# Causal multi-head attention, output projection and a normalised feed-forward block

A Trainium2 kernel in raw Bass, and a series of changes to it. Each change is traced through the code, then its result is given.

`attention` works through 16 pairs of heads, each split into 8 query blocks and 40 slots, by a static list `ORDER` that every engine walks in the same sequence. The tensor engine writes row-maximum chunks and small transposes into ring banks, scores into lane banks and weighted sums into Z banks; the scalar engine takes exponentials, GpSimd the low halves of the probabilities, and the vector engine the maxima and the division by the softmax sum. Counting semaphores such as `ring_ready`, `lane_read`, `slot_used` and `z_done` order the engines, and the thresholds count ring, lane, slot and block entries of `ORDER`. `feed_forward` then runs 8 blocks of 512 tokens, with `xs`, `base` and `res` in two slots chosen by the block's parity. There, semaphores that open at `START` let the first iterations pass.

## The inputs

The reference program's inputs, by name, type and shape:

~~~text
L0_attn_resid: float32 [2, 2048, 256]
L0_attn_W_Q: float32 [256, 16, 64]
L0_attn_W_K: float32 [256, 16, 64]
L0_attn_W_V: float32 [256, 16, 64]
L0_attn_W_out: float32 [64, 16, 256]
L0_attn_b_out: float32 [256]
L0_ffn_ln_gamma: float32 [256]
L0_ffn_ln_beta: float32 [256]
L0_ffn_fc1_q: int32 [256, 1024]
L0_ffn_fc1_scales: float32 [2, 1024]
L0_ffn_fc1_bias: float32 [1024]
L0_ffn_fc2_q: int32 [1024, 256]
L0_ffn_fc2_scales: float32 [8, 256]
L0_ffn_fc2_bias: float32 [256]
~~~

## The kernel

This version passes the check below. Parts that the changes do not touch are left out, as marked.

~~~python
from contextlib import ExitStack
import concourse.bass as bass
from concourse import mybir
F32 = mybir.dt.float32
F32R = mybir.dt.float32r
BF16 = mybir.dt.bfloat16
F16 = mybir.dt.float16
I32 = mybir.dt.int32
ALU = mybir.AluOpType
ACT = mybir.ActivationFunctionType
AX = mybir.AxisListType
P = 128
B, S, D = 2, 2048, 256
H, C = 16, 64
F, G = 1024, 128
DT = D // P
FT = F // P
PAIRS = H // 2
UNITS = B * PAIRS
ST = S // P
QB = 512
NQ = S // QB
NBLK = 2 * NQ
TPB = QB // P
VW = 2 * C + 1
VS = VW + 1
VZ = C + 1
START = 1
LAG = 3
NP = 5
NEG = -1.0e30
TINY = 2.0 ** -60
EXPONENT = 0x7F800000
EPS = 1e-5
SCALE = C ** -0.5
SCORE = 16.0
SHIFT = 5.545177444479562 * SCORE
TOKB = B * NQ
def block_of(n):
    return n % 2, n // 2
SLOTS = [(n, s) for n in range(NBLK) for s in range(2 * (block_of(n)[1] + 1))]
SLOT0 = [min(i for i, (m, _) in enumerate(SLOTS) if m == n) for n in range(NBLK)]
SLOTN = [max(i for i, (m, _) in enumerate(SLOTS) if m == n) for n in range(NBLK)]
NSLOT = len(SLOTS)
def chunks_of(n):
    q = block_of(n)[1]
    return [("chunk", n, t, c) for c in range(q + 1) for t in range(TPB)]
def chunk_width(n, t, c):
    return QB if c < block_of(n)[1] else P * (t + 1)
def slot_tiles(n, s):
    first = TPB * block_of(n)[1]
    keys = (2 * s, 2 * s + 1) if 2 * s < first else (first, first + 3) if 2 * s == first else (first + 1, first + 2)
    return [(i, k, max(0, k - first)) for i, k in enumerate(keys)]
def slot_cols(n, s):
    (_, _, f), (_, _, g) = slot_tiles(n, s)
    return slice(P * f, 2 * QB - P * g)
def tile_col(u, f, t):
    return P * t if u == 0 else QB + P * (t - f)
def last_slot_tile(n, t):
    return max((n, s, i) for m, s in SLOTS if m == n for i, _, f in slot_tiles(n, s) if f <= t)
GROUP_LIST = [("q", 0), ("q", 1), ("q", 2), ("k", 0), ("k", 1), ("k", 2), ("q", 3), ("k", 3)]
GROUPS = len(GROUP_LIST)
EARLY, LATE = {27: 0, 29: 1, 31: 2, 34: 3, 36: 4, 38: 5}, {0: 6, 1: 7}
V_STEPS = [7, 11, 16, 19]
FIRST_MAXIMA, TAIL_MAXIMA = {37: 3, 38: 3, 39: 3}, [2, 2, 1]
AHEAD_SLOTS, TAIL_SCORES = 2, [0, 1, 3]
DVE_SHARE = 0.80
AHEAD_BLOCKS = 2
MAXES = 4
Z_BANKS = 2
RINGS = 3
LANES = 3
FIRST_W = 2
PEAKS = 1 + 3 * PAIRS + 1
X_PEAK = [0, PEAKS - 1]
W_STEPS = {12: 2, 16: 3, 20: 4, 24: 5, 28: 6, 32: 7}
X_PEAK_STEPS = [4, 8, 12, 16]
X_SPLIT_STEPS = [4, 10, 14, 22]
def step_base(i):
    pe = 0.43 * sum(TPB - f for _, _, f in slot_tiles(*SLOTS[i])) / TPB
# ... lines 81 to 91 left out
def chunk_cost(x):
    return 0.08 + 0.00105 * chunk_width(*x[1:])
# ... lines 94 to 103 left out
def spread_chunks():
    steps = [[] for _ in SLOTS]
    waiting = [x for n in range(NBLK) for x in chunks_of(n) if x not in first_maxima()]
    credit = 0.0
    time = [step_base(i)[0] for i in range(NSLOT)]
    for i in range(NSLOT):
        need = max([sum(chunk_cost(x) for x in waiting if x[1] <= n) * time[i] / sum(time[i:SLOT0[n] - 2])
                    for n in range(1, NBLK) if SLOT0[n] - 2 > i] + [0.0])
        credit = min(credit, 0.3) + DVE_SHARE * time[i] - step_base(i)[1]
        done = 0.0
        while waiting and waiting[0][1] <= SLOTS[i][0] + AHEAD_BLOCKS:
            cost = chunk_cost(waiting[0])
            if done + cost / 2 > max(need, credit):
# ... lines 117 to 127 left out
SPREAD = spread_chunks()
# ... lines 129 to 147 left out
def pair_order(m):
    more = m < UNITS - 1
    def step(work, ring):
        out = []
        for k, x in enumerate(work):
            out += [x] + ring[-(-len(ring) * k // len(work)):-(-len(ring) * (k + 1) // len(work))]
        return out
# ... lines 155 to 157 left out
    for i in range(NSLOT):
        ring = [(x[0], m, *x[1:]) for kind in ("turn", "chunk") for x in SPREAD[i] if x[0] == kind]
        ring += [("group", m, LATE[i])] if i in LATE else []
        if more:
            ring += [("group", m + 1, EARLY[i])] if i in EARLY else []
            k = FIRST_MAXIMA.get(i, 0)
            ring, first = ring + first[:k], first[k:]
            ring += [("values", m + 1, V_STEPS.index(i))] if i in V_STEPS else []
        work = [("scores", m, i, 0), ("scores", m, i, 1)] if i >= AHEAD_SLOTS else []
        work += [("products", m, i - LAG, 0), ("products", m, i - LAG, 1)] if i >= LAG else []
        order += step(work, ring) if work else ring
        if i - LAG in SLOTN:
            order.append(("outputs", m, SLOTN.index(i - LAG)))
        order += side[i]
        order += [("out", m, block_of(n)[1]) for n in range(1, NBLK, 2) if SLOTN[n] + LAG + 3 == i]
    ahead = [("scores", m + 1, i, u) for i in range(AHEAD_SLOTS) for u in range(2)] if more else []
    for k, i in enumerate(range(NSLOT - LAG, NSLOT)):
        order += [("products", m, i, 0), ("products", m, i, 1)]
        if i in SLOTN:
            order.append(("outputs", m, SLOTN.index(i)))
# ... lines 178 to 196 left out
ORDER = first_order() + [x for m in range(UNITS) for x in pair_order(m)]
# ... lines 198 to 200 left out
RING_AT = places(("chunk", "turn", "values", "group", "peaks", "scales"))
LANE_AT = places(("scores", "out"))
def peaks_before(at):
    seen = ORDER[:ORDER.index(at)]
    return sum((x[0] in ("w_peak", "x_peak")) + (x[0] == "x_peak" and x[3] == NQ - 1) for x in seen)
def lane_place(what, m, i, u=0):
    return LANE_AT[(what, m, i, u) if what == "scores" else (what, m, i)]
def attention(nc, shared, early_in, xT, wqkv, zT_dram, wout):
    with ExitStack() as ctx:
        def sb(name, shape, dt=F32):
            return ctx.enter_context(nc.sbuf_tensor(name, shape, dt))
        def sem(name):
            return ctx.enter_context(nc.semaphore(name))
# ... lines 214 to 227 left out
        w_raw_rest = sb("w_raw_rest", [P, PAIRS - FIRST_W, DT, 3 * P])
        w_hi = sb("w_hi", [P, PAIRS, DT, 3 * P], F16)
        w_lo = sb("w_lo", [P, PAIRS, DT, 3 * P], F16)
        v = sb("v", [P, 2, ST, 2, VS], F16)
        p_full = sb("p_full", [P, NP, 2 * QB])
        p_hi = sb("p_hi", [P, NP, 2 * QB], F16)
        p_lo = sb("p_lo", [P, NP, 2 * QB], F16)
        row_max = sb("row_max", [P, MAXES, TPB, NQ])
        neg_max = sb("neg_max", [P, 2, TPB])
        z_rcp = sb("z_rcp", [P, 2, TPB])
        z_pair = sb("z_pair", [P, ST, 2, C])
        z_T = sb("z_T", [P, NQ, QB])
        x_peak = sb("x_peak", [P, NQ])
        peak = sb("peak", [P, PEAKS])
        top = sb("top", [PEAKS, 1])
        top_diag = sb("top_diag", [PEAKS, PEAKS])
        bound = sb("bound", [P, PEAKS])
        power = sb("power", [P, PEAKS], I32)
        scale = sb("scale", [P, PEAKS], I32)
# ... lines 247 to 249 left out
        psum = ctx.enter_context(nc.psum_tensor("psum", [P, 8, QB], F32))
        LANE, RING, Z = 0, LANES, LANES + RINGS
# ... lines 252 to 257 left out
        w_hi_done, w_split = sem("w_hi_done"), sem("w_split")
        hi_ready = sem("hi_ready")
        copied = [sem("copied0"), sem("copied1")]
        v_hi_ready, v_ready = sem("v_hi_ready"), sem("v_ready")
        lane_ready, lane_read = sem("lane_ready"), sem("lane_read")
        ring_ready, ring_read = sem("ring_ready"), sem("ring_read")
        neg_ready = sem("neg_ready")
        probs_split = sem("probs_split")
        slot_used = sem("slot_used")
        rcp_ready = sem("rcp_ready")
        z_done = sem("z_done")
        z_stored = sem("z_stored")
        block = ctx.enter_context(nc.Block())
        SHIFT_ROWS = 6
        CONSTS = 13
        def reach(eng, semaphore, value):
            if value > 0:
                eng.wait_ge(semaphore, value)
        def w_raw(p):
            return w_raw_first[:, p, :, :] if p < FIRST_W else w_raw_rest[:, p - FIRST_W, :, :]
        def lane_bank(a):
            return psum[:, LANE + a % LANES, :]
        def z_bank(at):
            return psum[:, Z + at % Z_BANKS, 0:TPB * VZ].rearrange("p (t w) -> p t w", t=TPB)
        @block.sync
        def _(sp):
            def load_w(p0, p1):
                dst = w_raw_rest if p0 else w_raw_first
                sp.dma_start(dst[:, :, :, :], wqkv[p0:p1, :, :, :].rearrange("g p d n -> p g d n")
                             ).then_inc(w_loaded[int(p0 > 0)], 16)
            def load_x(b, u):
                if b:
                    sp.wait_ge(x_split, NQ)
                sp.dma_start(x_raw[:, u, :, :],
                             xT[b:b + 1, :, :, QB * u:QB * u + QB].rearrange("b p d s -> (b p) d s")).then_inc(x_loaded[u], 16)
            def copy_group(m, g):
                kind, u = GROUP_LIST[g]
                cols = slice(QB * u, QB * u + QB)
                at = m * GROUPS + g
                reach(sp, copied[at % 2], 32 * (at // 2))
                for h in range(2):
                    sp.sem_inc(passed, 1)
                    sp.wait_ge(hi_ready, at * 2 + h + 1)
                    sp.sem_inc(passed, 1)
                    src, other = slice(C * h, C * h + C), slice(C - C * h, 2 * C - C * h)
                    a = (qa if kind == "q" else ka)[src, h, cols]
                    dst = qb[src, h, cols] if kind == "q" else ka[other, h, cols]
                    sp.dma_start(dst, a).then_inc(copied[at % 2], 16)
            def store(m):
                if m == UNITS - 1:
                    sp.wait_ge(x_split, B * NQ)
                    sp.wait_ge(z_stored, 16 * PAIRS)
                    sp.dma_start(shared[0][:, :].rearrange("p (g t) -> p g t", g=PAIRS), zT_dram[0]).then_inc(early_in, 16)
                    sp.dma_start(shared[1][:, :].rearrange("p (g d) -> p g d", g=PAIRS), wout).then_inc(early_in, 16)
                sp.wait_ge(lane_read, lane_place("out", m, NQ - 1) + 1)
                sp.sem_inc(passed, 1)
                b, p = m // PAIRS, m % PAIRS
                sp.dma_start(zT_dram[b * NQ:b * NQ + NQ, :, p:p + 1, :].rearrange("q p g t -> p q (g t)"),
                             z_T[:, :, :]).then_inc(z_stored, 16)
            for what, m, *x in ORDER:
                if what == "load_w":
                    load_w(*x)
                if what == "load_x":
                    load_x(*x)
                if what == "group":
                    copy_group(m, *x)
                if what == "store":
                    store(m)
            sp.wait_ge(z_stored, 16 * UNITS)
        @block.gpsimd
        def _(pool):
            nc.gpsimd.memset(ident[:, :], 0.0).then_inc(consts, 1)
            nc.gpsimd.memset(ident_b[:, :], 0.0).then_inc(consts, 1)
            nc.gpsimd.memset(mask_q[:, :], 0.0).then_inc(consts, 1)
            nc.gpsimd.memset(mask_k[:, :], 0.0).then_inc(consts, 1)
            nc.gpsimd.memset(row_sel[:, :, :], 0.0).then_inc(consts, 1)
            nc.gpsimd.memset(ones[:, :], 1.0).then_inc(consts, 1)
            nc.gpsimd.memset(v[:, :, :, :, 0:1], 1.0).then_inc(consts, 1)
            nc.gpsimd.memset(v[:, :, :, :, VW:VS], 0.0).then_inc(consts, 1)
            pool.wait_ge(consts, 8)
            for m in (ident, ident_b):
                nc.gpsimd.affine_select(out=m[:, :], in_=m[:, :], compare_op=ALU.not_equal, fill=1.0, base=0,
                                        pattern=[[-1, P]], channel_multiplier=1).then_inc(consts, 1)
            nc.gpsimd.affine_select(out=mask_q[:, :], in_=mask_q[:, :], compare_op=ALU.is_ge, fill=NEG, base=0,
                                    pattern=[[-1, P]], channel_multiplier=1).then_inc(consts, 1)
            nc.gpsimd.affine_select(out=mask_k[:, :], in_=mask_k[:, :], compare_op=ALU.is_ge, fill=NEG, base=0,
                                    pattern=[[1, P]], channel_multiplier=-1).then_inc(consts, 1)
            nc.gpsimd.affine_select(out=row_sel[:, :, :], in_=row_sel[:, :, :], compare_op=ALU.not_equal, fill=1.0 / SCORE,
                                    base=0, pattern=[[-1, TPB], [0, P]], channel_multiplier=1).then_inc(consts, 1)
            rows = [(b[r:r + C, h, :], 0.0) for h, r in ((0, C), (1, 0)) for b in (qb, kb)]
            rows += [(kb[r:r + TPB, h, :], SCORE) for h, r in ((0, C), (1, 0))]
            pool.wait_ge(consts, CONSTS)
            for k, (dst, value) in enumerate(rows):
                if k:
                    pool.wait_ge(shift_rows, k)
                nc.gpsimd.memset(dst, value).then_inc(shift_rows, 1)
            pool.wait_ge(shift_rows, SHIFT_ROWS)
            def low_probs(m, i):
                at = m * NSLOT + i
                cols = slot_cols(*SLOTS[i])
                pool.wait_ge(lane_read, lane_place("scores", m, i, 1) + 1)
                nc.gpsimd.tensor_tensor(p_lo[:, at % NP, cols], p_full[:, at % NP, cols], p_hi[:, at % NP, cols],
                                        ALU.subtract).then_inc(probs_split, 1)
            for what, m, *x in ORDER:
                if what == "scores" and x[1] == 1:
                    low_probs(m, x[0])
        @block.scalar
        def _(act):
            def split_x(b, u):
                act.wait_ge(scaled, 1 if b == 0 else 3)
                nc.scalar.activation(x_hi[:, b, :, QB * u:QB * u + QB], x_raw[:, u, :, :], ACT.Copy,
                                     scale=scale[:, X_PEAK[b]:X_PEAK[b] + 1].bitcast(F32)).then_inc(x_hi_done, 1)
            def split_w(p):
                act.wait_ge(scaled, 1 if p < FIRST_W else 2)
                for k in range(3):
                    cols, s = slice(P * k, P * k + P), 1 + 3 * p + k
                    nc.scalar.activation(w_hi[:, p, :, cols], w_raw(p)[:, :, cols], ACT.Copy,
                                         scale=scale[:, s:s + 1].bitcast(F32)).then_inc(w_hi_done, 1)
            def group(m, g):
                kind, u = GROUP_LIST[g]
                r = RING_AT[("group", m, g)]
                act.wait_ge(ring_ready, r + 1)
                bank = psum[:, RING + r % RINGS, :]
                for h in range(2):
                    rows = slice(C * h, C * h + C)
                    dst = (qa if kind == "q" else ka)[rows, h, QB * u:QB * u + QB]
                    if kind == "q":
                        last = nc.scalar.activation(dst, bank[rows, :], ACT.Copy,
                                                    scale=q_scale[rows, m // PAIRS, m % PAIRS:m % PAIRS + 1])
                    else:
                        last = nc.scalar.activation(dst, bank[rows, :], ACT.Copy)
                    last.then_inc(hi_ready, 1)
            def probs(m, i, u):
                at, a = m * NSLOT + i, lane_place("scores", m, i, u)
                _, _, f = slot_tiles(*SLOTS[i])[u]
                to = slice(tile_col(u, f, f), tile_col(u, f, TPB))
                if u == 0:
                    reach(act, slot_used, at - NP + 1)
                act.wait_ge(lane_ready, a + 1)
                nc.scalar.activation(p_hi[:, at % NP, to], lane_bank(a)[:, P * f:QB], ACT.Exp, scale=1.0 / SCORE)
                nc.scalar.activation(p_full[:, at % NP, to], lane_bank(a)[:, P * f:QB], ACT.Exp,
                                     scale=1.0 / SCORE).then_inc(lane_read, 1)
            def out_rows(m, q):
                a = lane_place("out", m, q)
                reach(act, z_stored, 16 * m)
                act.wait_ge(lane_ready, a + 1)
                nc.scalar.activation(z_T[:, q, :], lane_bank(a), ACT.Copy,
                                     scale=z_scale[:, m // PAIRS, m % PAIRS:m % PAIRS + 1]).then_inc(lane_read, 1)
            for what, m, *x in ORDER:
                if what == "x":
                    split_x(*x)
                if what == "w":
                    split_w(*x)
                if what == "group":
                    group(m, *x)
                if what == "scores":
                    probs(m, *x)
                if what == "out":
                    out_rows(m, *x)
        @block.vector
        def _(dve):
            def bank_of(r):
                return psum[:, RING + r % RINGS, :]
# ... lines 421 to 427 left out
            def chunk(r, m, n, t, c):
                nc.vector.reduce_max(row_max[:, n % MAXES, t, c:c + 1], bank_of(r)[:, 0:chunk_width(n, t, c)],
                                     AX.X).then_inc(ring_read, 1)
                if ("chunk", n, t, c) == chunks_of(n)[-1]:
                    dve.wait_ge(ring_read, r + 1)
                    nc.vector.tensor_reduce(neg_max[:, n % 2, :], row_max[:, n % MAXES, :, 0:block_of(n)[1] + 1],
                                            axis=AX.X, op=ALU.max, negate=True).then_inc(neg_ready, 1)
            def turn(r, m, n):
                h, q = block_of(n)
                r0 = C if h == 0 else 0
                nc.vector.scalar_tensor_tensor(
                    out=qb[r0:r0 + TPB, h, QB * q:QB * q + QB].rearrange("r (t c) -> r t c", t=TPB),
                    in0=bank_of(r)[0:TPB, 0:P].unsqueeze(1).to_broadcast([TPB, TPB, P]), scalar=SHIFT,
                    in1=row_sel[:, :, :], op0=ALU.add, op1=ALU.mult).then_inc(ring_read, 1)
            def group(r, m, g):
                kind, u = GROUP_LIST[g]
                cols = slice(QB * u, QB * u + QB)
                for h in range(2):
                    dve.wait_ge(hi_ready, (m * GROUPS + g) * 2 + h + 1)
                    src, other = slice(C * h, C * h + C), slice(C - C * h, 2 * C - C * h)
                    if kind == "q":
                        last = nc.vector.scalar_tensor_tensor(
                            out=qa[other, h, cols], in0=bank_of(r)[src, :],
                            scalar=q_scale[src, m // PAIRS, m % PAIRS:m % PAIRS + 1], in1=qa[src, h, cols],
                            op0=ALU.mult, op1=ALU.subtract)
                    else:
                        last = nc.vector.tensor_tensor(kb[src, h, cols], bank_of(r)[src, :], ka[src, h, cols], ALU.subtract)
                last.then_inc(ring_read, 1)
            def outputs(m, n):
                h, q = block_of(n)
                at = m * NBLK + n
                dve.wait_ge(slot_used, m * NSLOT + SLOTN[n] + 1)
                z = z_bank(at)
                nc.vector.reciprocal(z_rcp[:, at % 2, :], z[:, :, 0]).then_inc(rcp_ready, 1)
                if m:
                    dve.wait_ge(lane_ready, lane_place("out", m - 1, q) + 1)
                dve.wait_ge(rcp_ready, at + 1)
                nc.vector.tensor_tensor(z_pair[:, TPB * q:TPB * q + TPB, h, :], z[:, :, 1:VZ],
                                        z_rcp[:, at % 2, :].unsqueeze(2).to_broadcast([P, TPB, C]), ALU.mult).then_inc(z_done, 1)
            def x_peaks(m, b, u):
                dve.wait_ge(x_loaded[u], 16 * b + 16)
                nc.vector.tensor_reduce(x_peak[:, u:u + 1], x_raw[:, u, :, :], axis=AX.XY, op=ALU.max,
                                        apply_absolute_value=True).then_inc(peaked, 1)
                if u == NQ - 1:
                    dve.wait_ge(peaked, peaks_before(("x_peak", m, b, u)) + 1)
                    nc.vector.reduce_max(peak[:, X_PEAK[b]:X_PEAK[b] + 1], x_peak[:, :], AX.X).then_inc(peaked, 1)
            def w_peaks(p):
                dve.wait_ge(w_loaded[int(p >= FIRST_W)], 16)
                nc.vector.tensor_reduce(peak[:, 1 + 3 * p:4 + 3 * p], w_raw(p).rearrange("p d (k n) -> p k d n", k=3),
                                        axis=AX.XY, op=ALU.max, apply_absolute_value=True).then_inc(peaked, 1)
            counted = [0]
            def step(instruction):
                counted[0] += 1
                instruction.then_inc(topped, 1)
                dve.wait_ge(topped, counted[0])
            def peaks(r, c0, c1):
                n = c1 - c0
                step(nc.vector.reduce_max(top[0:n, :], bank_of(r)[0:n, 0:P], AX.X))
                nc.vector.tensor_scalar(top_diag[0:n, 0:n], ident[0:n, 0:n], top[0:n, :], None, ALU.mult).then_inc(ring_read, 1)
            def scales(r, c0, c1):
                step(nc.vector.tensor_scalar(bound[:, c0:c1], bank_of(r)[:, 0:c1 - c0], TINY, None, ALU.max))
                bits = bound[:, c0:c1].bitcast(I32)
                nc.vector.tensor_scalar(scale[:, c0:c1], bits, EXPONENT, EXPONENT, ALU.bitwise_and, ALU.bitwise_xor)
                step(nc.vector.tensor_scalar(power[:, c0:c1], bits, EXPONENT, None, ALU.bitwise_and))
                powers = power[:, :].bitcast(F32)
                w_powers = powers[:, 1:1 + 3 * PAIRS].rearrange("p (g k) -> p g k", k=3)
                batch, pairs = (1, slice(0, PAIRS)) if c1 == PEAKS else (0, slice(max(0, c0 - 1) // 3, (c1 - 1) // 3))
                if batch == 0:
                    step(nc.vector.scalar_tensor_tensor(out=qk_power[:, pairs], in0=w_powers[:, pairs, 0], scalar=SCORE * SCALE / 16.0,
                                                        in1=w_powers[:, pairs, 1], op0=ALU.mult, op1=ALU.mult))
                x_power = powers[:, X_PEAK[batch]:X_PEAK[batch] + 1]
                nc.vector.tensor_scalar(q_scale[:, batch, pairs], qk_power[:, pairs], x_power, x_power, ALU.mult, ALU.mult)
                step(nc.vector.tensor_scalar(z_scale[:, batch, pairs], w_powers[:, pairs, 2], x_power, 0.25, ALU.mult, ALU.mult))
                dve.sem_inc(scaled, 1)
                dve.sem_inc(ring_read, 1)
            def split_x(b, u):
                dve.wait_ge(x_hi_done, b * NQ + u + 1)
                nc.vector.scalar_tensor_tensor(out=x_lo[:, b, :, QB * u:QB * u + QB], in0=x_raw[:, u, :, :],
                                               scalar=scale[:, X_PEAK[b]:X_PEAK[b] + 1].bitcast(F32),
                                               in1=x_hi[:, b, :, QB * u:QB * u + QB], op0=ALU.mult,
                                               op1=ALU.subtract).then_inc(x_split, 1)
            def split_w(p):
                for k in range(3):
                    cols, s = slice(P * k, P * k + P), 1 + 3 * p + k
                    dve.wait_ge(w_hi_done, 3 * p + k + 1)
                    last = nc.vector.scalar_tensor_tensor(out=w_lo[:, p, :, cols], in0=w_raw(p)[:, :, cols],
                                                          scalar=scale[:, s:s + 1].bitcast(F32), in1=w_hi[:, p, :, cols],
                                                          op0=ALU.mult, op1=ALU.subtract)
                last.then_inc(w_split, 1)
            dve.wait_ge(consts, CONSTS)
            dve.wait_ge(shift_rows, SHIFT_ROWS)
            for what, m, *x in ORDER:
                if (what, m, *x) in RING_AT:
                    r = RING_AT[(what, m, *x)]
                    dve.wait_ge(ring_ready, r + 1)
                if what == "chunk":
                    chunk(r, m, *x)
                if what == "turn":
                    turn(r, m, *x)
                if what == "values":
# ... lines 528 to 545 left out
        def _(pe):
# ... lines 547 to 573 left out
            def chunk(r, m, n, t, c):
# ... lines 575 to 578 left out
                if t == 0 and h == 0:
                    g = max(GROUP_LIST.index(("q", q)), GROUP_LIST.index(("k", c)))
                    pe.wait_ge(ring_read, RING_AT[("group", m, g)] + 1)
                    for at in (m * GROUPS + g - 1, m * GROUPS + g):
                        pe.wait_ge(copied[at % 2], 32 * (at // 2 + 1))
                bank = ring_bank(r)
                last = nc.tensor.matmul(bank[:, 0:w], qa[:, h, P * tile:P * tile + P], ka[:, h, QB * c:QB * c + w],
# ... lines 586 to 589 left out
            def turn(r, m, n):
                pe.wait_ge(neg_ready, m * NBLK + n + 1)
                nc.tensor.transpose(ring_bank(r)[0:TPB, 0:P], neg_max[:, n % 2, :], ident[:, :]).then_inc(ring_ready, 1)
            def peaks(r, m, c0, c1):
                pe.wait_ge(peaked, peaks_before(("peaks", m, c0, c1)))
                nc.tensor.transpose(ring_bank(r)[0:c1 - c0, 0:P], peak[:, c0:c1], ident[:, :]).then_inc(ring_ready, 1)
            def scales(r, m, c0, c1):
                pe.wait_ge(ring_read, RING_AT[("peaks", m, c0, c1)] + 1)
                nc.tensor.matmul(ring_bank(r)[:, 0:c1 - c0], ones[0:c1 - c0, :], top_diag[0:c1 - c0, 0:c1 - c0], start=True,
                                 stop=True).then_inc(ring_ready, 1)
            def scores(m, i, u):
                n, s = SLOTS[i]
# ... lines 602 to 612 left out
                if k >= TPB * q:
                    last = nc.tensor.matmul(to[:, 0:P], ident_b[:, :], mask_k[:, :], start=False, stop=True)
                last.then_inc(lane_ready, 1)
            def products(m, i, u):
                n, s = SLOTS[i]
                h, q = block_of(n)
                at = m * NSLOT + i
                if u == 0:
                    pe.wait_ge(probs_split, at + 1)
                    if i == 0:
                        pe.wait_ge(ring_read, RING_AT[("values", m, NQ - 1)] + 1)
                _, k, f = slot_tiles(n, s)[u]
                for t in range(f, TPB):
                    if k == 0 and t == 0:
                        reach(pe, z_done, m * NBLK + n - Z_BANKS + 1)
                    z = z_bank(m * NBLK + n)[:, t, :]
                    cols = slice(tile_col(u, f, t), tile_col(u, f, t) + P)
                    last = (n, s, u) == last_slot_tile(n, t)
                    nc.tensor.matmul(z, p_hi[:, at % NP, cols], v[:, m % 2, k, h, 0:VZ], start=(k == 0 and t == 0),
                                     stop=False, skip_group_check=True)
                    nc.tensor.matmul(z[:, 1:VZ], p_hi[:, at % NP, cols], v[:, m % 2, k, h, VZ:VW], start=False,
                                     stop=False, skip_group_check=True)
                    done = nc.tensor.matmul(z, p_lo[:, at % NP, cols], v[:, m % 2, k, h, 0:VZ],
                                            start=False, stop=last, skip_group_check=True)
                if u == 1:
                    done.then_inc(slot_used, 1)
            def turn_outputs(m, q):
                a = lane_place("out", m, q)
                pe.wait_ge(z_done, m * NBLK + 2 * q + 2)
                reach(pe, lane_read, a - LANES + 1)
                for u in range(TPB):
                    last = nc.tensor.transpose(lane_bank(a)[:, P * u:P * u + P],
                                               z_pair[:, TPB * q + u, :, :].rearrange("p h c -> p (h c)"), ident[:, :])
                last.then_inc(lane_ready, 1)
            pe.wait_ge(consts, CONSTS)
            for what, m, *x in ORDER:
                if (what, m, *x) in RING_AT:
# ... lines 650 to 668 left out
def feed_forward(nc, shared, early_in, x, zT_dram, b_out, gamma, beta, q1, s1, b1, q2, s2, b2, out):
    with ExitStack() as ctx:
        def sb(name, shape, dt=F32):
            return ctx.enter_context(nc.sbuf_tensor(name, shape, dt))
        def sem(name):
            return ctx.enter_context(nc.semaphore(name))
# ... lines 675 to 702 left out
        psum = ctx.enter_context(nc.psum_tensor("psum2", [P, 8, QB], F32))
        WO, HT, FC, ZO = 0, 2, 4, 6
# ... lines 705 to 723 left out
        ZQ = 4
        GQ = PAIRS // ZQ
        W_STEPS = 3
        MLAG = 3
        def quarter(t, u):
            return t[:, GQ * u:GQ * u + GQ, :]
        @block.sync
        def _(sp):
            for started in (stored[0], stored[1]):
                sp.sem_inc(started, START)
            def load_z(i):
                for u in range(ZQ):
                    sp.wait_ge(z_split, i * ZQ - ZQ + u + 1)
                    sp.sem_inc(passed, 1)
                    sp.dma_start(quarter(z_raw, u), zT_dram[bass.ds(i, 1), :, GQ * u:GQ * u + GQ, :].rearrange("i p g t -> (i p) g t")
                                 ).then_inc(z_in[u], 16)
            def load_x(i, k):
                sp.dma_start(xs[:, k, :, :], x_blk[bass.ds(i, 1), :, :, :].rearrange("i p t d -> (i p) t d")).then_inc(x_in[k], 16)
            sp.dma_start(q1s, q1.rearrange("(k p) f -> p k f", p=P)).then_inc(q1_in, 16)
            for k in range(DT):
                sp.dma_start(s1s[:, k, :], s1[k:k + 1, :].to_broadcast([P, F])).then_inc(q1_in, 16)
            sp.dma_start(bo_s[:, :], b_out.unsqueeze(0).to_broadcast([P, D])).then_inc(biases_in, 16)
            sp.dma_start(b2_s[:, :], b2.unsqueeze(0).to_broadcast([P, D])).then_inc(biases_in, 16)
            sp.dma_start(gam[:, :], gamma).then_inc(biases_in, 16)
            sp.dma_start(bet[:, :], beta).then_inc(biases_in, 16)
            sp.dma_start(b1_s[:, :], b1).then_inc(biases_in, 16)
            load_x(0, 0)
            load_z(1)
            sp.wait_ge(wo_split, 2)
            sp.dma_start(q2s, q2.rearrange("(k p) f -> p k f", p=P)).then_inc(q2_in, 16)
            for k in range(FT):
                sp.dma_start(s2s[:, k, :], s2[k:k + 1, :].to_broadcast([P, D])).then_inc(q2_in, 16)
            load_x(1, 1)
            def store(i, k):
                sp.wait_ge(res_ready, i + 1 + START)
                sp.dma_start(out_blk[bass.ds(i, 1), :, :, :].rearrange("i p t d -> (i p) t d"),
                             res[:, k, :, :]).then_inc(stored[k], 16)
            for i in range(TOKB - 2):
                load_z(i + 2)
                store(i, i % 2)
                load_x(i + 2, i % 2)
            for k in range(2):
                store(TOKB - 2 + k, k)
            for k in range(2):
                sp.wait_ge(stored[k], 16 * (TOKB // 2) + START)
        def over_blocks(eng, step):
            for i in range(TOKB - 2):
                step(i, i % 2, 2)
            step(TOKB - 2, 0, 1)
            step(TOKB - 1, 1, 0)
        Z_AT = {4: 0, 5: 1, 6: 2, 7: 3}
        @block.gpsimd
        def _(pool):
            pool.sem_inc(a_split, START)
            nc.gpsimd.memset(identF[:, :], 0.0).then_inc(idF, 1)
            pool.wait_ge(idF, 1)
            nc.gpsimd.affine_select(out=identF[:, :], in_=identF[:, :], compare_op=ALU.not_equal, fill=1.0, base=0,
                                    pattern=[[-1, P]], channel_multiplier=1).then_inc(idF, 1)
            def step(i, k, more):
                for f in range(FT):
                    pool.wait_ge(act_ready, i * FT + f + 1 + START)
                    nc.gpsimd.tensor_tensor(a_lo[:, f, :], a_full[:, f % 2, :], a_hi[:, f, :].bitcast(F32),
                                            ALU.subtract).then_inc(a_split, 1)
            for i in range(2):
                for u in range(ZQ):
                    pool.wait_ge(z_hi_done, i * ZQ + u + 1)
                    nc.gpsimd.tensor_tensor(quarter(z_lo, u), quarter(z_raw, u), quarter(z_hi, u).bitcast(F32),
                                            ALU.subtract).then_inc(z_split, 1)
            pool.wait_ge(w2_high, 1)
            nc.gpsimd.tensor_tensor(w2_lo[:, :, :], w2_full, w2_hi[:, :, :].bitcast(F32), ALU.subtract).then_inc(w2_low, 1)
            over_blocks(pool, step)
        @block.tensor
        def _(pe):
# ... lines 797 to 803 left out
            def out_projection(i):
                pe.wait_ge(wo_read, i + START)
                for g in range(PAIRS):
                    if g % GQ == 0:
# ... lines 808 to 814 left out
            def turn(i):
                pe.wait_ge(norm_ready, i + 1)
                for d in range(DT):
                    for t in range(TPB):
                        last = nc.tensor.transpose(psum[:, HT + d, P * t:P * t + P], xn[:, t, P * d:P * d + P], identF[:, :])
                last.then_inc(hT_ps, 1)
            def fc1(i, f):
                pe.wait_ge(act_ready, i * FT + max(0, f - 1) + START)
                cols = slice(P * f, P * f + P)
                for d in range(DT):
# ... lines 825 to 827 left out
            def fc2(i, f):
                pe.wait_ge(a_split, i * FT + f + 1 + START)
                if f == 0:
                    pe.wait_ge(w2_low, 1)
                    pe.wait_ge(fc2_read, i + START)
                for t in range(TPB):
                    cols = slice(P * t, P * t + P)
                    last = passes(psum[:, ZO + t // 2, D * (t % 2):D * (t % 2) + D], (a_hi[:, f, cols], a_lo[:, f, cols]),
                                  (w2_hi[:, f, :], w2_lo[:, f, :]), f == 0 and t % 2 == 0, f == FT - 1)
                last.then_inc(fc2_used, 1)
            def step(i, k, more):
                pe.wait_ge(hT_ready, i + 1)
                for f in range(FT + MLAG):
                    if f < FT:
                        fc1(i, f)
                    if f >= MLAG:
                        fc2(i, f - MLAG)
                if more:
                    turn(i + 1)
                if more == 2:
                    out_projection(i + 2)
# ... lines 849 to 856 left out
        def _(act):
            act.sem_inc(act_ready, START)
            act.sem_inc(preloaded, START)
            def root(n):
                act.wait_ge(var_ready, n + 1)
                nc.scalar.activation(std[:, :], var_e[:, :], ACT.Sqrt).then_inc(std_ready, 1)
            def split_z(i, u):
                act.wait_ge(z_in[u], i * 16)
                act.wait_ge(wo_ready, i * ZQ - ZQ + u + 1)
                nc.scalar.activation(quarter(z_hi, u), quarter(z_raw, u), ACT.Copy).then_inc(z_hi_done, 1)
            def step(i, k, more):
                for f in range(FT):
                    act.wait_ge(fc1_ready, i * FT + f + 1 + START)
                    act.wait_ge(fc2_used, i * FT + START)
                    act.wait_ge(a_split, i * FT + max(0, f - 1) + START)
                    for dst in (a_hi[:, f, :], a_full[:, f % 2, :]):
                        last = nc.scalar.activation(dst, psum[:, FC + f % 2, :], ACT.Silu, bias=b1_s[:, f:f + 1])
                    last.then_inc(act_ready, 1)
                    if more == 2 and f in Z_AT:
                        split_z(i + 2, Z_AT[f])
                    if more and f in ROOTS_AT:
                        root(3 * i + 2 + ROOTS_AT.index(f))
                root(3 * i + 4 if more else 3 * i + 2)
                if more:
                    preload_silu(i + 1)
            def preload_silu(n):
                act.wait_ge(preloaded, n + START)
                nc.scalar.activation(preload[:, :], b1_s[:, 0:1], ACT.Silu).then_inc(preloaded, 1)
            ROOTS_AT = (3, 5)
            act.wait_ge(early_in, 16 * 2)
            for u in range(ZQ):
                nc.scalar.activation(quarter(z_hi, u), quarter(z_raw, u), ACT.Copy).then_inc(z_hi_done, 1)
            for u in range(ZQ):
                split_z(1, u)
            root(0)
            root(1)
            act.wait_ge(w2_split, 2)
            nc.scalar.activation(w2_hi[:, :, :], w2_full, ACT.Copy).then_inc(w2_high, 1)
            act.wait_ge(biases_in, 16 * 5)
            preload_silu(0)
            over_blocks(act, step)
        @block.vector
        def _(dve):
            for started in (wo_read, fc2_read, res_ready):
                dve.sem_inc(started, START)
            class Chain:
                def __init__(self, sem, at):
                    self.sem, self.at = sem, at
                def done(self, instruction):
# ... lines 906 to 914 left out
            def normalise(chain, src, dst, n):
                for t in range(TPB):
                    last = nc.vector.bn_stats(stats[:, t, :], src[:, t, :])
                chain.done(last)
                dve.sem_inc(passed, 1)
                for t in range(TPB):
                    last = nc.vector.bn_aggr(mv[:, t, :], stats[:, t, :])
                chain.done(last)
                nc.vector.tensor_scalar(var_e[:, :], mv[:, :, 1], EPS, None, ALU.add).then_inc(var_ready, 1)
                dve.wait_ge(std_ready, n + 1)
                chain.done(nc.vector.reciprocal(rstd[:, :], std[:, :]))
                for t in range(TPB):
                    last = nc.vector.tensor_scalar(dst[:, t, :], src[:, t, :], mv[:, t, 0:1], rstd[:, t:t + 1],
                                                   ALU.subtract, ALU.mult)
                return last
            NORMS, LAST = 9, 3
# ... lines 931 to 958 left out
            def step(i, k, more):
                if more:
                    to_norms(i + 1, 1 - k, 3 * i + 2)
                    if more == 2:
                        split_z(i + 2)
                    to_hT(i + 1)
                chain = Chain(last_norm, i * LAST)
                dve.wait_ge(fc2_used, i * FT + FT + START)
                dve.wait_ge(first_norms, i * NORMS + NORMS)
                dve.wait_ge(res_ready, i + START)
                sums = psum[:, ZO:ZO + 2, :].rearrange("p k (t d) -> p (k t) d", t=2)
                nc.vector.scalar_tensor_tensor(out=o[:, :, :], in0=sums, scalar=0.5, in1=base[:, k, :, :],
                                               op0=ALU.mult, op1=ALU.add).then_inc(fc2_read, 1)
                dve.wait_ge(fc2_read, i + 1 + START)
                dve.wait_ge(stored[k], (((i - k) // 2) * 16 if isinstance(i, int) else (i - k) * 8) + START)
                last = normalise(chain, o, res[:, k, :, :], 3 * i + 4 if more else 3 * i + 2)
                last.then_inc(res_ready, 1)
# ... lines 976 to 989 left out
def build(nc, x, xT, wqkv, wout, b_out, gamma, beta, q1, s1, b1, q2, s2, b2, out):
    zT_dram = nc.dram_tensor("zT_dram", [TOKB, P, PAIRS, QB], F32, kind="Internal").ap()
    with ExitStack() as ctx:
        shared = [ctx.enter_context(nc.sbuf_tensor(name, [P, n], F32)) for name, n in (("shared_z", PAIRS * QB), ("shared_w", PAIRS * D))]
        early_in = ctx.enter_context(nc.semaphore("early_in"))
        attention(nc, shared, early_in, xT, wqkv, zT_dram, wout)
        feed_forward(nc, shared, early_in, x, zT_dram, b_out, gamma, beta, q1, s1, b1, q2, s2, b2, out)
def kernel(**inputs):
# ... lines 998 to 1014 left out
    d = {n.removesuffix("_dram"): nc.dram_tensor(n, v.shape, mybir.dt.from_np(v.dtype), kind="ExternalInput").ap()
         for n, v in arrays.items()}
    out = nc.dram_tensor("out_dram", (B, S, D), F32, kind="ExternalOutput").ap()
# ... lines 1018 to 1021 left out
~~~

## The check

Each version is built for the chip and then run in the instruction-level simulator with its race detector on. The run must end, and the outputs must be finite and agree with the reference within bounds. A version can fail by a data race (a PSUM bank conflict among them), a semaphore race, a deadlock, NaN or inf, wrong values, a read of memory that it has not written, or a refusal by the build. The simulator fills memory that was never written with NaN and refuses most reads of bytes that still belong to an earlier tile.

## Change 1, to the kernel above

~~~diff
--- before.py
+++ after.py
@@ -234,7 +234,7 @@
         p_lo = sb("p_lo", [P, NP, 2 * QB], F16)
         row_max = sb("row_max", [P, MAXES, TPB, NQ])
         neg_max = sb("neg_max", [P, 2, TPB])
-        z_rcp = sb("z_rcp", [P, 2, TPB])
+        z_rcp = sb("z_rcp", [P, TPB])
         z_pair = sb("z_pair", [P, ST, 2, C])
         z_T = sb("z_T", [P, NQ, QB])
         x_peak = sb("x_peak", [P, NQ])
@@ -458,12 +458,12 @@
                 at = m * NBLK + n
                 dve.wait_ge(slot_used, m * NSLOT + SLOTN[n] + 1)
                 z = z_bank(at)
-                nc.vector.reciprocal(z_rcp[:, at % 2, :], z[:, :, 0]).then_inc(rcp_ready, 1)
+                nc.vector.reciprocal(z_rcp[:, :], z[:, :, 0]).then_inc(rcp_ready, 1)
                 if m:
                     dve.wait_ge(lane_ready, lane_place("out", m - 1, q) + 1)
                 dve.wait_ge(rcp_ready, at + 1)
                 nc.vector.tensor_tensor(z_pair[:, TPB * q:TPB * q + TPB, h, :], z[:, :, 1:VZ],
-                                        z_rcp[:, at % 2, :].unsqueeze(2).to_broadcast([P, TPB, C]), ALU.mult).then_inc(z_done, 1)
+                                        z_rcp[:, :].unsqueeze(2).to_broadcast([P, TPB, C]), ALU.mult).then_inc(z_done, 1)
             def x_peaks(m, b, u):
                 dve.wait_ge(x_loaded[u], 16 * b + 16)
                 nc.vector.tensor_reduce(x_peak[:, u:u + 1], x_raw[:, u, :, :], axis=AX.XY, op=ALU.max,
~~~

The change shrinks z_rcp from two alternating halves to one [P, TPB] buffer, which every call of outputs writes with its reciprocal and reads in its multiply. Two things are to be checked: whether each reciprocal into z_rcp is ordered after the previous block's multiply has finished reading it, and whether the wait on rcp_ready still makes each multiply read its own block's reciprocals.

`outputs` runs once per block, 8 blocks in each of 16 pairs, so `at` ends at 127. Its reciprocal waits only on `slot_used`, which the tensor engine raises after the block's last product. That engine entered the block behind `reach(pe, z_done, m * NBLK + n - Z_BANKS + 1)`; with `Z_BANKS = 2` this is `at - 1`, the multiply two blocks back.

Take blocks 126 and 127, in pair 15. Block 127's products needed `z_done` at 126, which block 125's multiply supplies. `turn_outputs` of q = 2 also asks for 126, and q = 3 asks for 128. Block 7's chunks and turn precede its scores at slot 32, `outputs` of block 6 stands at step 34, and no next pair is prepared, so no ring work waits in between. The Trainium skill's VectorE page says the flush between vector instructions is not a data-visibility fence.

`rcp_ready` rises once per reciprocal, so `at + 1` is the block's own and each multiply reads its own values. But block 127's reciprocal overwrites `z_rcp` with no edge from block 126's multiply: a data race.

Verdict: it fails with a data race.

Result: the version failed with a data race.

~~~text
RaceCondition: Single-core race (core 0)
WRITE(z_rcp) without proper synchronization with prior op READ(z_rcp) which is DVE instruction #2247, but this WRITE is only synchronized with DVE instructions through #2246.
Prior Instruction I-12432 : DVE TensorTensor wait:S[rcp_ready]>=127 out=[dt.float32@z_pair_set+1536:[[2048, 128], [128, 4], [1, 64]]] in=[dt.float32@psum_set+3073:[[4096, 128], [65, 4], [1, 64]], dt.float32@z_rcp_set:[[4, 128], [1, 4], [0, 64]]] op=AluOpType.mult  update:S[z_done]++1
Current Instruction I-12434 : DVE Reciprocal wait:S[slot_used]>=640 out=[dt.float32@z_rcp_set:[[4, 128], [1, 4]]] in=[dt.float32@psum_set+3584:[[4096, 128], [65, 4]]]  update:S[rcp_ready]++1
~~~

## Change 2, to the kernel above

This one passes the check and is taken as given; a later change starts from it.

~~~diff
--- before.py
+++ after.py
@@ -165,7 +165,10 @@
             ring += [("values", m + 1, V_STEPS.index(i))] if i in V_STEPS else []
         work = [("scores", m, i, 0), ("scores", m, i, 1)] if i >= AHEAD_SLOTS else []
         work += [("products", m, i - LAG, 0), ("products", m, i - LAG, 1)] if i >= LAG else []
-        order += step(work, ring) if work else ring
+        if i - LAG in SLOT0:
+            order += step(work[:2], ring) + work[2:]
+        else:
+            order += step(work, ring) if work else ring
         if i - LAG in SLOTN:
             order.append(("outputs", m, SLOTN.index(i - LAG)))
         order += side[i]
@@ -435,6 +438,8 @@
             def turn(r, m, n):
                 h, q = block_of(n)
                 r0 = C if h == 0 else 0
+                if m == 0 and n == 0:
+                    dve.wait_ge(shift_rows, SHIFT_ROWS)
                 nc.vector.scalar_tensor_tensor(
                     out=qb[r0:r0 + TPB, h, QB * q:QB * q + QB].rearrange("r (t c) -> r t c", t=TPB),
                     in0=bank_of(r)[0:TPB, 0:P].unsqueeze(1).to_broadcast([TPB, TPB, P]), scalar=SHIFT,
@@ -482,6 +487,8 @@
                 dve.wait_ge(topped, counted[0])
             def peaks(r, c0, c1):
                 n = c1 - c0
+                if c0 == 0:
+                    dve.wait_ge(consts, CONSTS)
                 step(nc.vector.reduce_max(top[0:n, :], bank_of(r)[0:n, 0:P], AX.X))
                 nc.vector.tensor_scalar(top_diag[0:n, 0:n], ident[0:n, 0:n], top[0:n, :], None, ALU.mult).then_inc(ring_read, 1)
             def scales(r, c0, c1):
@@ -514,8 +521,6 @@
                                                           scalar=scale[:, s:s + 1].bitcast(F32), in1=w_hi[:, p, :, cols],
                                                           op0=ALU.mult, op1=ALU.subtract)
                 last.then_inc(w_split, 1)
-            dve.wait_ge(consts, CONSTS)
-            dve.wait_ge(shift_rows, SHIFT_ROWS)
             for what, m, *x in ORDER:
                 if (what, m, *x) in RING_AT:
                     r = RING_AT[(what, m, *x)]
@@ -760,8 +765,10 @@
                              res[:, k, :, :]).then_inc(stored[k], 16)
             for i in range(TOKB - 2):
                 load_z(i + 2)
+                sp.wait_ge(wo_read, i + 1 + START)
+                sp.sem_inc(passed, 1)
+                load_x(i + 2, i % 2)
                 store(i, i % 2)
-                load_x(i + 2, i % 2)
             for k in range(2):
                 store(TOKB - 2 + k, k)
             for k in range(2):
~~~

## Change 3, to the kernel above

~~~diff
--- before.py
+++ after.py
@@ -67,7 +67,6 @@
 DVE_SHARE = 0.80
 AHEAD_BLOCKS = 2
 MAXES = 4
-Z_BANKS = 2
 RINGS = 3
 LANES = 3
 FIRST_W = 2
@@ -234,7 +233,8 @@
         p_lo = sb("p_lo", [P, NP, 2 * QB], F16)
         row_max = sb("row_max", [P, MAXES, TPB, NQ])
         neg_max = sb("neg_max", [P, 2, TPB])
-        z_rcp = sb("z_rcp", [P, 2, TPB])
+        z_rcp = sb("z_rcp", [P, TPB])
+        z_sum = sb("z_sum", [P, TPB, C])
         z_pair = sb("z_pair", [P, ST, 2, C])
         z_T = sb("z_T", [P, NQ, QB])
         x_peak = sb("x_peak", [P, NQ])
@@ -264,7 +264,7 @@
         neg_ready = sem("neg_ready")
         probs_split = sem("probs_split")
         slot_used = sem("slot_used")
-        rcp_ready = sem("rcp_ready")
+        z_read = sem("z_read")
         z_done = sem("z_done")
         z_stored = sem("z_stored")
         block = ctx.enter_context(nc.Block())
@@ -277,8 +277,6 @@
             return w_raw_first[:, p, :, :] if p < FIRST_W else w_raw_rest[:, p - FIRST_W, :, :]
         def lane_bank(a):
             return psum[:, LANE + a % LANES, :]
-        def z_bank(at):
-            return psum[:, Z + at % Z_BANKS, 0:TPB * VZ].rearrange("p (t w) -> p t w", t=TPB)
         @block.sync
         def _(sp):
             def load_w(p0, p1):
@@ -358,9 +356,18 @@
                 pool.wait_ge(lane_read, lane_place("scores", m, i, 1) + 1)
                 nc.gpsimd.tensor_tensor(p_lo[:, at % NP, cols], p_full[:, at % NP, cols], p_hi[:, at % NP, cols],
                                         ALU.subtract).then_inc(probs_split, 1)
+            def normalise(m, n):
+                h, q = block_of(n)
+                pool.wait_ge(z_read, m * NBLK + n + 1)
+                if m:
+                    pool.wait_ge(lane_ready, lane_place("out", m - 1, q) + 1)
+                nc.gpsimd.tensor_tensor(z_pair[:, TPB * q:TPB * q + TPB, h, :], z_sum[:, :, :],
+                                        z_rcp[:, :].unsqueeze(2).to_broadcast([P, TPB, C]), ALU.mult).then_inc(z_done, 1)
             for what, m, *x in ORDER:
                 if what == "scores" and x[1] == 1:
                     low_probs(m, x[0])
+                if what == "outputs":
+                    normalise(m, *x)
         @block.scalar
         def _(act):
             def split_x(b, u):
@@ -454,16 +461,13 @@
                         last = nc.vector.tensor_tensor(kb[src, h, cols], bank_of(r)[src, :], ka[src, h, cols], ALU.subtract)
                 last.then_inc(ring_read, 1)
             def outputs(m, n):
-                h, q = block_of(n)
-                at = m * NBLK + n
                 dve.wait_ge(slot_used, m * NSLOT + SLOTN[n] + 1)
-                z = z_bank(at)
-                nc.vector.reciprocal(z_rcp[:, at % 2, :], z[:, :, 0]).then_inc(rcp_ready, 1)
-                if m:
-                    dve.wait_ge(lane_ready, lane_place("out", m - 1, q) + 1)
-                dve.wait_ge(rcp_ready, at + 1)
-                nc.vector.tensor_tensor(z_pair[:, TPB * q:TPB * q + TPB, h, :], z[:, :, 1:VZ],
-                                        z_rcp[:, at % 2, :].unsqueeze(2).to_broadcast([P, TPB, C]), ALU.mult).then_inc(z_done, 1)
+                reach(dve, z_done, m * NBLK + n)
+                z = psum[:, Z:Z + 2, 0:2 * VW].rearrange("p k (t w) -> p k t w", t=2)
+                nc.vector.reciprocal(z_rcp[:, :].rearrange("p (k t) -> p k t", k=2), z[:, :, :, 0])
+                nc.vector.tensor_reduce(z_sum[:, :, :].rearrange("p (k t) c -> p k t c", k=2),
+                                        z[:, :, :, 1:VW].rearrange("p k t (a c) -> p k t c a", a=2),
+                                        axis=AX.X, op=ALU.add).then_inc(z_read, 1)
             def x_peaks(m, b, u):
                 dve.wait_ge(x_loaded[u], 16 * b + 16)
                 nc.vector.tensor_reduce(x_peak[:, u:u + 1], x_raw[:, u, :, :], axis=AX.XY, op=ALU.max,
@@ -624,18 +628,15 @@
                 _, k, f = slot_tiles(n, s)[u]
                 for t in range(f, TPB):
                     if k == 0 and t == 0:
-                        reach(pe, z_done, m * NBLK + n - Z_BANKS + 1)
-                    z = z_bank(m * NBLK + n)[:, t, :]
+                        reach(pe, z_read, m * NBLK + n)
+                    z = psum[:, Z + t // 2, VW * (t % 2):VW * (t % 2) + VW]
                     cols = slice(tile_col(u, f, t), tile_col(u, f, t) + P)
-                    last = (n, s, u) == last_slot_tile(n, t)
-                    nc.tensor.matmul(z, p_hi[:, at % NP, cols], v[:, m % 2, k, h, 0:VZ], start=(k == 0 and t == 0),
+                    nc.tensor.matmul(z, p_hi[:, at % NP, cols], v[:, m % 2, k, h, 0:VW], start=(k == 0 and t % 2 == 0),
                                      stop=False, skip_group_check=True)
-                    nc.tensor.matmul(z[:, 1:VZ], p_hi[:, at % NP, cols], v[:, m % 2, k, h, VZ:VW], start=False,
-                                     stop=False, skip_group_check=True)
-                    done = nc.tensor.matmul(z, p_lo[:, at % NP, cols], v[:, m % 2, k, h, 0:VZ],
-                                            start=False, stop=last, skip_group_check=True)
+                    last = nc.tensor.matmul(z[:, 0:1 + C], p_lo[:, at % NP, cols], v[:, m % 2, k, h, 0:1 + C],
+                                            start=False, stop=(n, s, u) == last_slot_tile(n, t), skip_group_check=True)
                 if u == 1:
-                    done.then_inc(slot_used, 1)
+                    last.then_inc(slot_used, 1)
             def turn_outputs(m, q):
                 a = lane_place("out", m, q)
                 pe.wait_ge(z_done, m * NBLK + 2 * q + 2)
~~~

The change packs the z sums two tiles per bank over two fixed banks, sums them into z_sum on the vector engine, and moves the final multiply to GpSimd. Two things are to be checked: whether z_read orders both vector reads of the banks and the write of z_rcp before their consumers, and whether start at t % 2 == 0 leaves both tiles of each bank correctly accumulated.

`outputs` issues the reciprocal and then the `tensor_reduce` that carries `.then_inc(z_read, 1)`. The Trainium skill's PSUM page gives VectorE a strict FIFO queue, so a count of `m * NBLK + n + 1` covers both bank reads and the writes of `z_rcp` and `z_sum`. GpSimd's `normalise` waits for `m * NBLK + n + 1`; the tensor engine starts a block behind `reach(pe, z_read, m * NBLK + n)`, after every earlier block was read. In return `reach(dve, z_done, m * NBLK + n)` holds the next reciprocal until all earlier multiplies finished. `normalise` waits for the vector half of its own entry of `ORDER`, and each other wait names an earlier entry, so no circle forms.

Two tiles take 2 × 129 = 258 of a bank's 512 columns. At k = 0, `f` is 0 and t runs 0 to 3. Tile 0 clears bank `Z`'s bits and tile 1, without start, finds its bits clear and overwrites; tiles 2 and 3 do the same in `Z + 1`. No later key starts again, so sums accumulate. The `p_lo` product adds on columns 0 to 64, set just before, and the reduce adds the two 64-column halves.

Verdict: it passes the check.

Result: the version passed the check.

## Change 4, on top of change 2

~~~diff
--- before.py
+++ after.py
@@ -67,8 +67,8 @@
 DVE_SHARE = 0.80
 AHEAD_BLOCKS = 2
 MAXES = 4
-Z_BANKS = 2
-RINGS = 3
+Z_BANKS = 1
+RINGS = 4
 LANES = 3
 FIRST_W = 2
 PEAKS = 1 + 3 * PAIRS + 1
@@ -165,10 +165,7 @@
             ring += [("values", m + 1, V_STEPS.index(i))] if i in V_STEPS else []
         work = [("scores", m, i, 0), ("scores", m, i, 1)] if i >= AHEAD_SLOTS else []
         work += [("products", m, i - LAG, 0), ("products", m, i - LAG, 1)] if i >= LAG else []
-        if i - LAG in SLOT0:
-            order += step(work[:2], ring) + work[2:]
-        else:
-            order += step(work, ring) if work else ring
+        order += step(work, ring) if work else ring
         if i - LAG in SLOTN:
             order.append(("outputs", m, SLOTN.index(i - LAG)))
         order += side[i]
~~~

The change gives one bank from Z to the ring, making Z_BANKS 1 and RINGS 4, and again spreads ring work among all scores and products. Two things are to be checked: whether products can wait on z_done for the preceding block's outputs without a cycle among the engines, and whether row_max and neg_max are reused only after their readers finish with four ring banks.

The banks are 3 lanes, 4 ring and 1 Z, which is 8, and four tiles of 65 columns fill 260 of 512. With `Z_BANKS = 1` a block's first product waits for `z_done` at `m * NBLK + n`, the multiply of the block before. Since `SLOTN` of that block is `SLOT0` of this one less 1, its `outputs` follows the products of the preceding step; for block 0 it stands in the previous pair's closing loop. That `outputs` needs `slot_used` from products already issued, its own `rcp_ready`, and an output transpose of the pair before. Ring work spread among the products lies behind it in `ORDER`, so the blocked tensor engine owes it nothing.

In the printed lines `RINGS` enters `r % RINGS` and the place of `Z`, not `r` or `ORDER`. The transpose that reads `neg_max[:, n % 2, :]` waits on `neg_ready`, raised by the reduction that reads `row_max`, and the vector engine waits on its `ring_ready` before `turn`. Chunks of block n + 2 enter `SPREAD` only once `SLOTS[i][0]` is n, when block n's scores already use that turn's rows. Block n + 4 reuses `row_max` later still. The next pair's first maxima start at step 37, after block 7's turn. Both buffers are free when rewritten.

Verdict: it passes the check.

Result: the version passed the check.

## Change 5, on top of change 4

~~~diff
--- before.py
+++ after.py
@@ -435,8 +435,6 @@
             def turn(r, m, n):
                 h, q = block_of(n)
                 r0 = C if h == 0 else 0
-                if m == 0 and n == 0:
-                    dve.wait_ge(shift_rows, SHIFT_ROWS)
                 nc.vector.scalar_tensor_tensor(
                     out=qb[r0:r0 + TPB, h, QB * q:QB * q + QB].rearrange("r (t c) -> r t c", t=TPB),
                     in0=bank_of(r)[0:TPB, 0:P].unsqueeze(1).to_broadcast([TPB, TPB, P]), scalar=SHIFT,
@@ -518,6 +516,8 @@
                                                           scalar=scale[:, s:s + 1].bitcast(F32), in1=w_hi[:, p, :, cols],
                                                           op0=ALU.mult, op1=ALU.subtract)
                 last.then_inc(w_split, 1)
+            dve.wait_ge(consts, CONSTS)
+            dve.wait_ge(shift_rows, SHIFT_ROWS)
             for what, m, *x in ORDER:
                 if (what, m, *x) in RING_AT:
                     r = RING_AT[(what, m, *x)]
@@ -762,10 +762,8 @@
                              res[:, k, :, :]).then_inc(stored[k], 16)
             for i in range(TOKB - 2):
                 load_z(i + 2)
-                sp.wait_ge(wo_read, i + 1 + START)
-                sp.sem_inc(passed, 1)
+                store(i, i % 2)
                 load_x(i + 2, i % 2)
-                store(i, i % 2)
             for k in range(2):
                 store(TOKB - 2 + k, k)
             for k in range(2):
~~~

The change returns the vector engine's waits on consts and shift_rows to the head of its program and issues store before load_x, without the wait on wo_read. Two things are to be checked: whether the wait on res_ready inside store implies that all reads of xs[:, i % 2] precede load_x's overwrite, and whether consts and shift_rows reach their awaited values without any vector work.

`store(i, i % 2)` waits for `res_ready` at `i + 1 + START`, and `load_x(i + 2, i % 2)` follows on the same queue, where a wait holds the sequencer before dispatch. `res_ready` opens at `START` and rises once per vector `step`, on its last instruction. `to_norms(i + 1, 1 - k, 3 * i + 2)` stands at the head of step i, so block i's call came a step earlier; block 0's norms precede the loop, as the scalar engine's `root(0)` and `root(1)` show. Step i also passes `dve.wait_ge(first_norms, i * NORMS + NORMS)` and then uses `base[:, k, :, :]`. The count therefore covers block i's input, and `feed_forward` again reads line for line as the printed kernel.

GpSimd raises `consts` by 8 memsets and 5 `affine_select`s, 13, which is `CONSTS`. Its `rows` list has 4 zero entries and 2 `SCORE` entries, giving 6 for `SHIFT_ROWS`. Every wait in that stretch is on `consts` or `shift_rows`, raised by GpSimd alone. Both vector waits are thus released without vector work, and they precede the first entry of `ORDER`, hence every `turn`.

Verdict: it passes the check.

Result: the version passed the check.

## Change 6, to the kernel above

~~~diff
--- before.py
+++ after.py
@@ -482,6 +482,8 @@
                 dve.wait_ge(topped, counted[0])
             def peaks(r, c0, c1):
                 n = c1 - c0
+                if c0 == 0:
+                    dve.wait_ge(consts, CONSTS)
                 step(nc.vector.reduce_max(top[0:n, :], bank_of(r)[0:n, 0:P], AX.X))
                 nc.vector.tensor_scalar(top_diag[0:n, 0:n], ident[0:n, 0:n], top[0:n, :], None, ALU.mult).then_inc(ring_read, 1)
             def scales(r, c0, c1):
@@ -514,8 +516,6 @@
                                                           scalar=scale[:, s:s + 1].bitcast(F32), in1=w_hi[:, p, :, cols],
                                                           op0=ALU.mult, op1=ALU.subtract)
                 last.then_inc(w_split, 1)
-            dve.wait_ge(consts, CONSTS)
-            dve.wait_ge(shift_rows, SHIFT_ROWS)
             for what, m, *x in ORDER:
                 if (what, m, *x) in RING_AT:
                     r = RING_AT[(what, m, *x)]
~~~

The change removes the vector engine's opening waits on consts and shift_rows and puts a wait on consts alone into peaks when c0 is 0. Two things are to be checked: whether the first vector access to any GpSimd-built constant comes after that wait in peaks, and whether turn's writes into qb are ordered after the GpSimd memsets of the same rows.

The vector code reads two GpSimd-built constants in its printed lines: `ident` in `peaks` and `row_sel` in `turn`. The first `scales` raises `scaled` to 1, which `split_x` takes as enough for column `X_PEAK[0]`, 0, so the first `peaks` has c0 = 0 and meets `dve.wait_ge(consts, CONSTS)` before it reads `ident`. `row_sel` is filled by the last `affine_select`, increment 13 of 13, so it is covered too.

The memsets of the shift rows raise `shift_rows`, not `consts`. The first entry of `rows` is `qb[C:2C, 0, :]`, issued after `pool.wait_ge(consts, CONSTS)`: the same count of 13 releases this memset and the vector engine. `turn` for block 0 has h = 0 and `r0 = C`, so it writes rows 64 to 67 of `qb[:, 0, :]`, inside the memset's 64 rows. Its wait is `ring_ready`, raised by the tensor engine, whose own opening wait is `consts`. GpSimd's next signal, `probs_split`, belongs to scores that come after this turn.

No edge orders the two writes. A memset landing second would erase the shift: a data race.

Verdict: it fails with a data race.

Result: the version failed with a data race.

~~~text
RaceCondition: Single-core race (core 0)
WRITE(qb) without proper synchronization with prior op WRITE(qb) which is Pool instruction #19, but this WRITE is only synchronized with Pool instructions through #18.
Prior Instruction I-1296 :  PL Memset wait:S[consts]>=13 out=[dt.float16@qb_set+262144:[[4096, 64], [1, 2048]]] mode=Const constant=0  update:S[shift_rows]++1
Current Instruction I-7800 : DVE TensorScalarPtr wait:S[ring_ready]>=19 out=[dt.float16@qb_set+262144:[[4096, 4], [1, 512]]] in=[dt.float32@psum_set+1536:[[4096, 4], [0, 4], [1, 128]], 88.722839111673, dt.float16@row_sel_set:[[512, 4], [1, 512]]] op0=AluOpType.add reverse0=False op1=AluOpType.mult reverse1=False apply_transpose=False is_tensor_scalar_addr=False is_scalar_tensor_tensor=True is_tensor_tensor_scan=False negate_second_output=False  update:S[ring_read]++1
~~~
